# Rescheduling of the next batch's query/key transposes and cross-attention key groups inside the cross-attention loop

A Trainium2 kernel in raw Bass, reviewed for correctness before it was run.

## The reference

~~~python
import numpy as np
import jax
import jax.numpy as jnp
def _softmax(x, axis=-1):
    return jax.nn.softmax(x, axis=axis)
def _gelu(x):
    return jax.nn.gelu(x, approximate=True)
def _silu(x):
    return jax.nn.silu(x)
def _sigmoid(x):
    return jax.nn.sigmoid(x)
def _layernorm(x, axis=-1, eps=1e-05):
    m = jnp.mean(x, axis=axis, keepdims=True)
    v = jnp.var(x, axis=axis, keepdims=True)
    return (x - m) / jnp.sqrt(v + eps)
def _scatter_add(tgt, idx, src, axis=0):
    return tgt.at[idx].add(src)
def _segment_sum(src, seg, n):
    return jax.ops.segment_sum(src, seg, n)
kernel_name = 'mk_decoder_preln_d1_seqx_r2_f2cef7'
def setup_inputs(seed: int=0):
    np.random.seed(seed)
    _w = jnp.asarray
    def _rec_inputs():
        import jax
        import jax.numpy as jnp
        _rk = jax.random.key(seed)
        x = -0.0002928 + 1 * jax.random.normal(jax.random.fold_in(_rk, 1), (8, 224, 512), jnp.float32)
        _lenS = 224 - jax.random.randint(jax.random.fold_in(_rk, 7), (8,), 0, max(1, 224 // 4) + 1, jnp.int32)
        _lenS2 = 750 - jax.random.randint(jax.random.fold_in(_rk, 8), (8,), 0, max(1, 750 // 4) + 1, jnp.int32)
        _ctx_1024P = jax.random.normal(jax.random.fold_in(_rk, 11), (8, 16, 512), jnp.float32)
        _ctx_1024c = jax.random.dirichlet(jax.random.fold_in(_rk, 511), 0.3 * jnp.ones((16,), jnp.float32), (8, 750))
        _ctx_1024t = jnp.einsum('bsk,bkd->bsd', _ctx_1024c, _ctx_1024P)
        _ctx_1024t = _ctx_1024t * jax.lax.rsqrt(jnp.mean(jnp.square(_ctx_1024t)) + 1e-12) * 0.953939
        ctx_1024 = -1.39393e-06 + 0.999914 * (_ctx_1024t + 0.3 * jax.random.normal(jax.random.fold_in(_rk, 611), (8, 750, 512), jnp.float32))
        _validS = jnp.arange(224)[None, :] < _lenS[:, None]
        _validS2 = jnp.arange(750)[None, :] < _lenS2[:, None]
        _causal = jnp.tril(jnp.ones((224, 224), dtype=bool))
        mask_1x1xSxS2_fk0 = jnp.where(jnp.broadcast_to(_validS2[0:1, None, None, :], (1, 1, 224, 750)), 0.0, 1.0).astype(jnp.float32)
        return (x, ctx_1024, mask_1x1xSxS2_fk0)
    x, ctx_1024, mask_1x1xSxS2_fk0 = _rec_inputs()
    def _L0_attn_setup():
        import math
        import jax, jax.numpy as jnp
        import numpy as np
        B, T, C = (2, 1024, 512)
        H, N1, N2, N3 = (16, 6, 4, 6)
        HD = C // H
        def _rotary(T_, hd, dtype):
            inv_freq = 1.0 / 10000.0 ** (jnp.arange(0, hd, 2, dtype=jnp.float32) / hd)
            freqs = jnp.outer(jnp.arange(T_, dtype=jnp.float32), inv_freq)
            return (jnp.cos(freqs)[None, :, None, :].astype(dtype), jnp.sin(freqs)[None, :, None, :].astype(dtype))
        def _apply_rot(x, cos, sin):
            x1, x2 = (x[..., :x.shape[-1] // 2], x[..., x.shape[-1] // 2:])
            return jnp.concatenate([x1 * cos + x2 * sin, -x1 * sin + x2 * cos], axis=-1).astype(x.dtype)
        def _causal_bias(L, S, dtype):
            mask = jnp.triu(jnp.ones((L, S), bool), k=1)
            return jnp.where(mask, jnp.asarray(-jnp.inf, dtype), jnp.asarray(0.0, dtype))
        def _sdpa(q, k, v, scale):
            scores = jnp.einsum('bhtd,bhsd->bhts', q, k) * scale + _causal_bias(q.shape[-2], k.shape[-2], q.dtype)
            return jnp.einsum('bhts,bhsd->bhtd', jax.nn.softmax(scores, axis=-1), v)
        def _hyp_attn(q, k, v, curv):
            eps = 1e-06
            tq = jnp.sqrt(1.0 / curv + jnp.sum(q * q, axis=-1, keepdims=True))
            tk = jnp.sqrt(1.0 / curv + jnp.sum(k * k, axis=-1, keepdims=True))
            inner = jnp.einsum('bhtd,bhsd->bhts', q, k) - tq * jnp.swapaxes(tk, -1, -2)
            arg = jnp.maximum(-curv * inner, 1.0 + 1e-07)
            dis = jnp.sqrt(1.0 / curv) * jnp.arccosh(arg)
            scores = 1.0 / (eps + dis) + _causal_bias(q.shape[-2], k.shape[-2], q.dtype)
            return jnp.einsum('bhts,bhsd->bhtd', jax.nn.softmax(scores, axis=-1), v)
        key = jax.random.key(seed)
        k1, k2, k3 = jax.random.split(key, 3)
        return {'x': jax.random.normal(k1, (B, T, C), jnp.float32), 'qkv_w': jax.random.normal(k2, (3 * C, C), jnp.float32) * C ** (-0.5), 'proj_w': jax.random.normal(k3, (C, C), jnp.float32) * C ** (-0.5), 'proj_b': jnp.zeros((C,), jnp.float32), 'curvature': jnp.ones((1, N2, 1, 1), jnp.float32)}
    _L0_attn_all = _L0_attn_setup()
    _L0_attn_in = {k: v for k, v in _L0_attn_all.items() if k in ('qkv_w', 'proj_w', 'proj_b', 'curvature')}
    del _L0_attn_all
    def _L0_xattn_setup():
        import jax, jax.numpy as jnp
        import numpy as np
        B, T, E, H = (2, 1024, 512, 16)
        key = jax.random.key(seed)
        ks = jax.random.split(key, 8)
        std = 1.0 / np.sqrt(E)
        x = jax.random.normal(ks[0], (B, T, E), dtype=jnp.float32)
        y = jax.random.normal(ks[1], (B, T, E), dtype=jnp.float32)
        mask = jnp.tril(jnp.ones((T, T), dtype=jnp.float32))[None, None]
        Wq = jax.random.normal(ks[2], (E, E), dtype=jnp.float32) * std
        Wk = jax.random.normal(ks[3], (E, E), dtype=jnp.float32) * std
        Wv = jax.random.normal(ks[4], (E, E), dtype=jnp.float32) * std
        Wo = jax.random.normal(ks[5], (E, E), dtype=jnp.float32) * std
        bq = jnp.zeros((E,), jnp.float32)
        bk = jnp.zeros((E,), jnp.float32)
        bv = jnp.zeros((E,), jnp.float32)
        bo = jnp.zeros((E,), jnp.float32)
        return {'x': x, 'y': y, 'mask': mask, 'Wq': Wq, 'bq': bq, 'Wk': Wk, 'bk': bk, 'Wv': Wv, 'bv': bv, 'Wo': Wo, 'bo': bo, 'num_heads': H}
    _L0_xattn_all = _L0_xattn_setup()
    _L0_xattn_in = {k: v for k, v in _L0_xattn_all.items() if k in ('Wq', 'bq', 'Wk', 'bk', 'Wv', 'bv', 'Wo', 'bo')}
    del _L0_xattn_all
    def _L0_ffn_setup():
        import jax, jax.numpy as jnp
        import numpy as np
        H = 8
        KD = 128
        TOPK = 8
        NUM_KEYS = 128
        N_EXPERTS = NUM_KEYS * NUM_KEYS
        N_DIM = 512
        BN_EPS = 1e-05
        def gelu_new(x):
            c = jnp.sqrt(jnp.asarray(2.0 / jnp.pi, x.dtype))
            return 0.5 * x * (1.0 + jnp.tanh(c * (x + 0.044715 * x * x * x)))
        key = jax.random.key(seed)
        ks = jax.random.split(key, 5)
        b, s = (2, 512)
        x = jax.random.normal(ks[0], (b, s, N_DIM), dtype=jnp.float32)
        w_q = jax.random.normal(ks[1], (N_DIM, 2 * H * KD), dtype=jnp.float32) * 0.02
        bn_gamma = jnp.ones((2 * H * KD,), dtype=jnp.float32)
        bn_beta = jnp.zeros((2 * H * KD,), dtype=jnp.float32)
        keys = jax.random.normal(ks[2], (H, NUM_KEYS, 2, KD), dtype=jnp.float32) * 0.02
        down_embed = jax.random.normal(ks[3], (N_EXPERTS, N_DIM), dtype=jnp.float32) * 0.02
        up_embed = jax.random.normal(ks[4], (N_EXPERTS, N_DIM), dtype=jnp.float32) * 0.02
        return {'x': x, 'w_q': w_q, 'bn_gamma': bn_gamma, 'bn_beta': bn_beta, 'keys': keys, 'down_embed': down_embed, 'up_embed': up_embed}
    _L0_ffn_all = _L0_ffn_setup()
    _L0_ffn_in = {k: v for k, v in _L0_ffn_all.items() if k in ('w_q', 'bn_gamma', 'bn_beta', 'keys', 'down_embed', 'up_embed')}
    del _L0_ffn_all
    return {'x': x, 'ctx_1024': ctx_1024, 'mask_1x1xSxS2_fk0': mask_1x1xSxS2_fk0, 'L0_attn_qkv_w': _L0_attn_in['qkv_w'], 'L0_attn_proj_w': _L0_attn_in['proj_w'], 'L0_attn_proj_b': _L0_attn_in['proj_b'], 'L0_attn_curvature': _L0_attn_in['curvature'], 'L0_xattn_Wq': _L0_xattn_in['Wq'], 'L0_xattn_bq': _L0_xattn_in['bq'], 'L0_xattn_Wk': _L0_xattn_in['Wk'], 'L0_xattn_bk': _L0_xattn_in['bk'], 'L0_xattn_Wv': _L0_xattn_in['Wv'], 'L0_xattn_bv': _L0_xattn_in['bv'], 'L0_xattn_Wo': _L0_xattn_in['Wo'], 'L0_xattn_bo': _L0_xattn_in['bo'], 'L0_ffn_w_q': _L0_ffn_in['w_q'], 'L0_ffn_bn_gamma': _L0_ffn_in['bn_gamma'], 'L0_ffn_bn_beta': _L0_ffn_in['bn_beta'], 'L0_ffn_keys': _L0_ffn_in['keys'], 'L0_ffn_down_embed': _L0_ffn_in['down_embed'], 'L0_ffn_up_embed': _L0_ffn_in['up_embed']}
def reference(x, ctx_1024, mask_1x1xSxS2_fk0, L0_attn_qkv_w, L0_attn_proj_w, L0_attn_proj_b, L0_attn_curvature, L0_xattn_Wq, L0_xattn_bq, L0_xattn_Wk, L0_xattn_bk, L0_xattn_Wv, L0_xattn_bv, L0_xattn_Wo, L0_xattn_bo, L0_ffn_w_q, L0_ffn_bn_gamma, L0_ffn_bn_beta, L0_ffn_keys, L0_ffn_down_embed, L0_ffn_up_embed):
    import jax
    import jax.numpy as jnp
    def _L0_attn_ref(x, qkv_w, proj_w, proj_b, curvature):
        import math
        import jax, jax.numpy as jnp
        import numpy as np
        B, T, C = (2, 1024, 512)
        H, N1, N2, N3 = (16, 6, 4, 6)
        HD = C // H
        def _rotary(T_, hd, dtype):
            inv_freq = 1.0 / 10000.0 ** (jnp.arange(0, hd, 2, dtype=jnp.float32) / hd)
            freqs = jnp.outer(jnp.arange(T_, dtype=jnp.float32), inv_freq)
            return (jnp.cos(freqs)[None, :, None, :].astype(dtype), jnp.sin(freqs)[None, :, None, :].astype(dtype))
        def _apply_rot(x, cos, sin):
            x1, x2 = (x[..., :x.shape[-1] // 2], x[..., x.shape[-1] // 2:])
            return jnp.concatenate([x1 * cos + x2 * sin, -x1 * sin + x2 * cos], axis=-1).astype(x.dtype)
        def _causal_bias(L, S, dtype):
            mask = jnp.triu(jnp.ones((L, S), bool), k=1)
            return jnp.where(mask, jnp.asarray(-jnp.inf, dtype), jnp.asarray(0.0, dtype))
        def _sdpa(q, k, v, scale):
            scores = jnp.einsum('bhtd,bhsd->bhts', q, k) * scale + _causal_bias(q.shape[-2], k.shape[-2], q.dtype)
            return jnp.einsum('bhts,bhsd->bhtd', jax.nn.softmax(scores, axis=-1), v)
        def _hyp_attn(q, k, v, curv):
            eps = 1e-06
            tq = jnp.sqrt(1.0 / curv + jnp.sum(q * q, axis=-1, keepdims=True))
            tk = jnp.sqrt(1.0 / curv + jnp.sum(k * k, axis=-1, keepdims=True))
            inner = jnp.einsum('bhtd,bhsd->bhts', q, k) - tq * jnp.swapaxes(tk, -1, -2)
            arg = jnp.maximum(-curv * inner, 1.0 + 1e-07)
            dis = jnp.sqrt(1.0 / curv) * jnp.arccosh(arg)
            scores = 1.0 / (eps + dis) + _causal_bias(q.shape[-2], k.shape[-2], q.dtype)
            return jnp.einsum('bhts,bhsd->bhtd', jax.nn.softmax(scores, axis=-1), v)
        Bx, Tx, Cx = x.shape
        qkv = x @ qkv_w.T
        q, k, v = jnp.split(qkv, 3, axis=-1)
        q = q.reshape(Bx, Tx, H, HD)
        k = k.reshape(Bx, Tx, H, HD)
        v = v.reshape(Bx, Tx, H, HD)
        cos, sin = _rotary(Tx, HD, x.dtype)
        q = _apply_rot(q, cos, sin)
        k = _apply_rot(k, cos, sin)
        q, k, v = (jnp.swapaxes(t, 1, 2) for t in (q, k, v))
        outs = []
        outs.append(_sdpa(q[:, :N1], k[:, :N1], v[:, :N1], 1.0 / math.sqrt(HD)))
        outs.append(_hyp_attn(q[:, N1:N1 + N2], k[:, N1:N1 + N2], v[:, N1:N1 + N2], curvature))
        qn = q[:, N1 + N2:] / jnp.maximum(jnp.linalg.norm(q[:, N1 + N2:], axis=-1, keepdims=True), 1e-12)
        kn = k[:, N1 + N2:] / jnp.maximum(jnp.linalg.norm(k[:, N1 + N2:], axis=-1, keepdims=True), 1e-12)
        outs.append(_sdpa(qn, kn, v[:, N1 + N2:], math.sqrt(HD)))
        y = jnp.concatenate(outs, axis=1)
        y = jnp.swapaxes(y, 1, 2).reshape(Bx, Tx, Cx)
        return y @ proj_w.T + proj_b
    def _L0_xattn_ref(x, y, mask, Wq, bq, Wk, bk, Wv, bv, Wo, bo, num_heads):
        import jax, jax.numpy as jnp
        import numpy as np
        B, T, E, H = (2, 1024, 512, 16)
        Bx, Tq, Emb = x.shape
        Tkv = y.shape[1]
        d = Emb // num_heads
        q = (x @ Wq + bq).reshape(Bx, Tq, num_heads, d)
        k = (y @ Wk + bk).reshape(Bx, Tkv, num_heads, d)
        v = (y @ Wv + bv).reshape(Bx, Tkv, num_heads, d)
        scale = 1.0 / np.sqrt(d).astype(np.float32)
        att = scale * jnp.einsum('bthd,bThd->bhtT', q, k)
        att = att * mask - 10000000000.0 * (1.0 - mask)
        att = jax.nn.softmax(att, axis=-1)
        out = jnp.einsum('bhtT,bThd->bthd', att, v).reshape(Bx, Tq, Emb)
        return out @ Wo + bo
    def _L0_ffn_ref(x, w_q, bn_gamma, bn_beta, keys, down_embed, up_embed):
        import jax, jax.numpy as jnp
        import numpy as np
        H = 8
        KD = 128
        TOPK = 8
        NUM_KEYS = 128
        N_EXPERTS = NUM_KEYS * NUM_KEYS
        N_DIM = 512
        BN_EPS = 1e-05
        def gelu_new(x):
            c = jnp.sqrt(jnp.asarray(2.0 / jnp.pi, x.dtype))
            return 0.5 * x * (1.0 + jnp.tanh(c * (x + 0.044715 * x * x * x)))
        b, n, d = x.shape
        q = jnp.einsum('bnd,de->bne', x, w_q)
        mean = jnp.mean(q, axis=(0, 1))
        var = jnp.var(q, axis=(0, 1))
        q = (q - mean) * jax.lax.rsqrt(var + BN_EPS) * bn_gamma + bn_beta
        q = q.reshape(b, n, 2, H, KD).transpose(2, 0, 1, 3, 4)
        sim = jnp.einsum('pbnhd,hkpd->pbnhk', q, keys)
        sx, ix = jax.lax.top_k(sim[0], TOPK)
        sy, iy = jax.lax.top_k(sim[1], TOPK)
        all_scores = (sx[..., :, None] + sy[..., None, :]).reshape(b, n, H, TOPK * TOPK)
        all_indices = (ix[..., :, None] * NUM_KEYS + iy[..., None, :]).reshape(b, n, H, TOPK * TOPK)
        scores, pk = jax.lax.top_k(all_scores, TOPK)
        indices = jnp.take_along_axis(all_indices, pk, axis=-1)
        wd = down_embed[indices]
        wu = up_embed[indices]
        h = jnp.einsum('bnd,bnhkd->bnhk', x, wd)
        h = gelu_new(h)
        h = jax.nn.softmax(scores, axis=-1) * h
        out = jnp.einsum('bnhk,bnhkd->bnd', h, wu)
        return out
    x = x + _L0_attn_ref(_layernorm(x, axis=-1), L0_attn_qkv_w, L0_attn_proj_w, L0_attn_proj_b, L0_attn_curvature)
    x = x + _L0_xattn_ref(_layernorm(x, axis=-1), ctx_1024, mask_1x1xSxS2_fk0, L0_xattn_Wq, L0_xattn_bq, L0_xattn_Wk, L0_xattn_bk, L0_xattn_Wv, L0_xattn_bv, L0_xattn_Wo, L0_xattn_bo, 16)
    x = x + _L0_ffn_ref(_layernorm(x, axis=-1), L0_ffn_w_q, L0_ffn_bn_gamma, L0_ffn_bn_beta, L0_ffn_keys, L0_ffn_down_embed, L0_ffn_up_embed)
    return x
_drawn_inputs = setup_inputs
def setup_inputs(seed=0):
    import zlib
    import numpy as np
    out = dict(_drawn_inputs(seed))
    spreads = {'L0_attn_proj_b': (0.0, 0.1),
     'L0_attn_curvature': (1.0, 0.6),
     'L0_xattn_bq': (0.0, 0.343),
     'L0_xattn_bk': (0.0, 0.8),
     'L0_xattn_bv': (0.0, 0.1),
     'L0_xattn_bo': (0.0, 0.1),
     'L0_ffn_bn_gamma': (1.0, 0.6),
     'L0_ffn_bn_beta': (0.0, 0.8)}
    factors = {'L0_ffn_w_q': 8.0, 'L0_ffn_keys': 8.0, 'L0_ffn_down_embed': 8.0, 'L0_ffn_up_embed': 8.0}
    for name, (base, spread) in spreads.items():
        noise = np.random.default_rng([zlib.crc32(name.encode()), seed]).standard_normal(out[name].shape)
        drawn = base * np.exp(spread * noise) if base else spread * noise
        out[name] = jnp.asarray(drawn.astype(out[name].dtype))
    for name, factor in factors.items():
        out[name] = (out[name] * factor).astype(out[name].dtype)
    return out
~~~

## The kernel before

This version deadlocked:

~~~text
DeadlockException: Deadlock detected!
simulate(): machine quiescent with 13 timeline(s) still parked — deadlock:
  core 0 I-1215: parked on DeviceAcquire { device: Engine { engine: PE, component: WAIT_STAGE }, role: OTHER, parts: DeviceParts { mask: 65535, mode: 0 } }
  core 0 I-1215: parked on SemWait { wait: SyncWait { sync_type: semaphore, id: 119, ant_name: Some("k_ready"), wait_mode: sem_ge_reg, wait_value: None, wait_reg: Some("PE_tmp_1212") }, receive_overhead_ns: 29 }
  core 0 I-1216: parked on DeviceAcquire { device: Engine { engine: PE, component: WAIT_STAGE }, role: OTHER, parts: DeviceParts { mask: 65535, mode: 0 } }
  core 0 I-1217: parked on DeviceAcquire { device: Engine { engine: PE, component: WAIT_STAGE }, role: OTHER, parts: DeviceParts { mask: 65535, mode: 0 } }
  core 0 I-1218: parked on DeviceAcquire { device: Engine { engine: PE, component: WAIT_STAGE }, role: OTHER, parts: DeviceParts { mask: 65535, mode: 0 } }
  core 0 I-1220: parked on DeviceAcquire { device: Engine { engine: PE, component: WAIT_STAGE }, role: OTHER, parts: DeviceParts { mask: 65535, mode: 0 } }
  core 0 I-16695: parked on SemWait { wait: SyncWait { sync_type: semaphore, id: 164, ant_name: Some("x2_ready"), wait_mode: sem_ge_reg, wait_value: None, wait_reg: Some("SP_tmp_73") }, receive_overhead_ns: 0 }
[cut]
~~~

Parts that the change does not touch are left out, as marked.

~~~python
from contextlib import ExitStack
import concourse.bass as bass
from concourse import mybir
F32 = mybir.dt.float32
U32 = mybir.dt.uint32
ALU = mybir.AluOpType
ACT = mybir.ActivationFunctionType
AX_X = mybir.AxisListType.X
B, S, D = 8, 224, 512
SC = 750
H, HD = 16, 32
N_SDPA, N_HYP, N_COS = 6, 4, 6
N_DOT = N_SDPA + N_COS
HEADS = (*range(N_SDPA), *range(N_SDPA + N_HYP, H), *range(N_SDPA, N_SDPA + N_HYP))
P = 128
KC = D // P
TT = 112
NT = S // TT
CT, NC = 125, SC // 125
HC = SC // 2
HB = 3 * TT
NU = NT * H
HYW = TT + S
LN_EPS = 1e-5
NEG = -3.0e38
SQRT_HD = float(HD) ** 0.5
def spread(ap, axis, n):
    ap = ap.unsqueeze(axis)
    shape = list(ap.shape)
    shape[axis] = n
    return ap.to_broadcast(shape)
class Steps:
    def __init__(self, sem, per):
        self.sem, self.per = sem, per
    def at(self, b, n):
        return b * self.per + n
def self_units():
    return ([(t, h) for t in range(NT) for h in range(N_DOT)]
            + [(t, h) for t in range(NT) for h in range(N_DOT, H)])
UNITS = self_units()
N_SDOT = NT * N_DOT
OUT_FROM, V_FROM, V_SELF = 3, 11, 5
N_NORM = N_COS + N_HYP
NP = NU // 2
NRING = 4
ROOT_AT, LN_AT = 8, 13
RECIP_AT = 15
FRONT_PE = {0: [("turn_in", 0), ("turn_in", 1)],
            **{2 + 2 * j + i: [("qkv", j, i)] for j in range(3 * NT) for i in range(2)},
            **{14 + 2 * g + i: [("keys", g, i)] for g in range(4) for i in range(2)},
            22: [("turn_qk", 0), ("turn_qk", 1)], 23: [("turn_qk", 2)], 24: [("turn_qk", 3)], 25: [("turn_qk", 4)],
            26: [("turn_qk", 5)],
            **{27 + 2 * g + i: [("keys", 4 + g, i)] for g in range(2) for i in range(2)}}
FRONT_DVE = {0: [("act_in", 0), ("act_in", 1)], 2: [("rotate", 0)], 3: [("rotate", 1)],
             4: [("add_squares", 0)], 5: [("rotate", 2), ("add_squares", 1)], 6: [("rotate", 3), ("add_squares", 2)],
             7: [("add_squares", 3), ("close_sums", 0)], 8: [("factors", 0)],
             9: [("scale_qk", 0), ("scale_qk", 1)], 10: [("scale_qk", 2), ("scale_qk", 3)],
             12: [("keys_turned", 0)], 13: [("keys_turned", 1)]}
FRONT_ACT = {4: [("values", 0)], 7: [("values", 1)], 8: [("keys_out", 0)], 9: [("keys_out", 1)],
             10: [("keys_out", 2)], 11: [("keys_out", 3), ("turned", 0)], 12: [("turned", 2), ("turned", 3)],
             13: [("turned", 5)], 14: [("keys_out", 4)], 15: [("keys_out", 5)]}
def build_attention(nc, a, x2_dram):
    with ExitStack() as ctx:
        def sb(name, shape, dt=F32):
            return ctx.enter_context(nc.sbuf_tensor(name, shape, dt))
        def psum(name, shape):
            return ctx.enter_context(nc.psum_tensor(name, shape, F32))
        def sem(name):
            return ctx.enter_context(nc.semaphore(name))
        def steps(name, per):
            return Steps(sem(name), per)
        w_qkv = sb("w_qkv", [P, KC, 3 * D])
        w_proj = sb("w_proj", [P, KC, D])
        w_q = sb("w_q", [P, KC, D])
        w_k = sb("w_k", [P, KC, D])
        w_v = sb("w_v", [P, KC, D])
        w_o = sb("w_o", [P, KC, D])
        proj_b = sb("proj_b", [P, D])
        bv = sb("bv", [P, D])
        bo = sb("bo", [P, D])
        bq = sb("bq", [P, KC])
        bk = sb("bk", [P, KC])
        rot_cos = sb("rot_cos", [TT, NT, HD])
        rot_sin = sb("rot_sin", [TT, NT, HD])
        curv = sb("curv", [P, N_HYP])
        mask = sb("mask", [TT, NT, SC])
        mask_bias = sb("mask_bias", [TT, NT, SC])
        ident = sb("ident", [P, P])
        causal = sb("causal", [TT, S])
        minus_half = sb("minus_half", [TT, NT])
        half = sb("half", [TT, 2 * NT * N_NORM])
        neg_curv = sb("neg_curv", [P, N_HYP])
        inv_curv = sb("inv_curv", [P, N_HYP])
        root_inv_curv = sb("root_inv_curv", [P, N_HYP])
        norm_add = sb("norm_add", [TT, N_NORM])
        factor = sb("factor", [TT, 2 * NT, H])
        x_in = sb("x_in", [TT, NT, D])
        ctx_t = sb("ctx_t", [P, KC, SC])
        k_t = sb("k_t", [P, KC, SC])
        v_c = sb("v_c", [CT, NC, D])
        x_b = sb("x_b", [TT, NT, D])
        x_n_all = sb("x_n", [P, NT, D])
        x_n = x_n_all[0:TT]
        act_t = sb("act_t", [P, KC, S])
        stats = sb("stats", [TT, NT, 6])
        mean_var = sb("mean_var", [TT, NT, 2])
        var_eps = sb("var_eps", [TT, NT])
        rstd = sb("rstd", [TT, NT])
        qk = sb("qk", [TT, 2 * NT, D + P])
        sums = sb("sums", [TT, 2 * NT, N_NORM])
        norms = sb("norms", [TT, 2 * NT, N_NORM])
        v_s = sb("v_s", [TT, NT, D])
        keys_t = sb("keys_t", [P, KC + 1, S])
        q_m = sb("q_m", [P, H + N_HYP, S])
        q_t = sb("q_t", [P, KC, S])
        ring = sb("ring", [TT, NRING, SC])
        flat = ring[:].rearrange("p i n -> p (i n)")
        neg_s = flat[:, 0:3 * S].rearrange("p (i n) -> p i n", i=3)
        prob = flat[:, 3 * S:6 * S].rearrange("p (i n) -> p i n", i=3)
        neg_max = sb("neg_max", [TT, NU])
        rot = sb("rot", [TT, 3, D])
        rot_a = rot[:, 0:2, :]
        rot_b = rot[:, 2, :]
        squares = rot[:, 0:2, N_SDPA * HD:D]
        arg = rot[:].rearrange("p i n -> p (i n)")[:, 0:3 * N_HYP * TT].rearrange("p (i n) -> p i n", i=3)
        hyp = qk[:, 0:3, 0:N_HYP * TT]
        prob_t = sb("prob_t", [P, 2, 2 * HB])
        row_sum = sb("row_sum", [TT, NU])
        inv_sum = sb("inv_sum", [NU, TT])
        head_rows = sb("head_rows", [NU, NT * KC, P])
        x1 = sb("x1", [TT, NT, D])
        x2 = x1
        inv_spread = x_n_all[:].rearrange("p t d -> p (t d)")[:, 0:NT * KC * TT].rearrange("p (t n) -> p t n", t=NT)
        ps_s = [psum(f"ps_s{i}", [P, 2, 512]) for i in range(2)]
        bank = [ps_s[0][:, 0, :], ps_s[0][:, 1, :], ps_s[1][:, 0, :], ps_s[1][:, 1, :]]
        ps_t = [psum(f"ps_t{i}", [P, 512]) for i in range(2)]
        ps_o = [psum(f"ps_o{i}", [P, 512]) for i in range(2)]
        def hyp_part(blocks, t, hh):
            return blocks[:, t:2 * t + 1, hh * TT:(hh + 1) * TT]
        def by_tile(ap):
            return ap.rearrange("p (k n) -> p k n", n=TT)
        def causal_of(t):
            return causal[:, (1 - t) * TT:S]
        passed_dve = sem("passed_dve")
        passed_pool = sem("passed_pool")
        w_k_in = sem("w_k_in")
        w_qkv_in = sem("w_qkv_in")
        weights_in = sem("weights_in")
        tables_in = sem("tables_in")
        x_loaded = steps("x_loaded", 16)
        ctx_loaded = steps("ctx_loaded", 16)
        consts = sem("consts")
        pool_consts = sem("pool_consts")
        var_ready = steps("var_ready", 2)
        rstd_ready = steps("rstd_ready", 2)
        xn_ready = steps("xn_ready", 2 * NT)
        xb_ready = steps("xb_ready", 1)
        in_tr = steps("in_tr", NT)
        in_ready = steps("in_ready", NT)
        act_tr = steps("act_tr", NT)
        act_ready = steps("act_ready", 3 * NT)
        k_done = steps("k_done", 2 * KC)
        k_ready = steps("k_ready", 2 * KC)
        qkv_done = steps("qkv_done", 3 * NT)
        rot_parts = steps("rot_parts", 2 * NT)
        rot_ready = steps("rot_ready", 2 * NT)
        vs_ready = steps("vs_ready", NT)
        sq_ready = steps("sq_ready", 2 * NT)
        sq_used = steps("sq_used", 2 * NT)
        sums_ready = steps("sums_ready", 1)
        norms_ready = steps("norms_ready", 1)
# ... lines 172 to 204 left out
        cpt_ready = steps("cpt_ready", 2 * NU)
        cpv_done = steps("cpv_done", NP)
        x2_ready = steps("x2_ready", NT)
        x2_stored = steps("x2_stored", 16)
# ... lines 209 to 248 left out
        def _(pe):
# ... lines 250 to 271 left out
            def keys_group(b, g, i):
# ... lines 273 to 291 left out
                if i == 1:
                    mm.then_inc(k_done.sem, 1)
            def turn_qk(b, g):
                t, r = g // 3, g % 3
                pe.wait_ge(qk_scaled.sem, qk_scaled.at(b, 2 * t + min(r, 1) + 1))
# ... lines 297 to 306 left out
            def front(b, k):
                for stage, *part in FRONT_PE.get(k, ()):
                    if stage == "turn_in":
                        turn_in(b, *part)
                    elif stage == "qkv":
                        qkv(b, *part)
                    elif stage == "keys":
                        keys_group(b, *part)
                    else:
                        turn_qk(b, *part)
            def hyp_scores(b, g):
                t, hh = g // N_HYP, g % N_HYP
# ... lines 319 to 411 left out
            def middle(b, prev):
# ... lines 413 to 419 left out
                if prev is not None:
                    cross_weigh(prev, NP - 1)
                    turn_sums()
                for g in range(N_HYP, N_HYP * NT):
# ... lines 424 to 463 left out
            def cross(b, following):
                for ready in q2_ready:
                    pe.wait_ge(ready.sem, ready.at(b, KC // 2))
                for p in range(NP + 1):
                    if p < NP:
                        cross_scores(b, p, 0)
                    if p >= 2:
                        cross_weigh(b, p - 2)
                    if p < NP:
                        cross_scores(b, p, 1)
                    if following is not None:
# ... lines 475 to 483 left out
            pe.wait_ge(pool_consts, 3)
            for k in range(2 * NP):
                front(0, k)
            pe.wait_ge(weights_in, 16 * 4)
# ... lines 488 to 491 left out
            cross(B - 1, None)
            cross_weigh(B - 1, NP - 1)
            turn_sums()
            spread_sums(B - 1, 1)
# ... lines 496 to 498 left out
        def _(dve):
# ... lines 500 to 513 left out
            def norm(b, src, k):
# ... lines 515 to 523 left out
                for t in range(NT):
                    nc.vector.tensor_scalar(x_n[:, t, :], src[:, t, :], mean_var[:, t, 0:1], rstd[:, t:t + 1],
                                            ALU.subtract, ALU.mult).then_inc(xn_ready.sem, 1)
            def act_out(b, t, src, turned, ready, n):
                dve.wait_ge(turned.sem, turned.at(b, t + 1))
                nc.vector.tensor_copy(act_t[:, :, t * TT:(t + 1) * TT],
                                      src[:, 0:KC * TT].rearrange("p (c n) -> p c n", c=KC)).then_inc(ready.sem, 1)
# ... lines 531 to 617 left out
                t, hh = g // N_HYP, g % N_HYP
                nk = (t + 1) * TT
                dve.wait_ge(hyp_done.sem, hyp_done.at(b, g + 1))
                nc.vector.tensor_scalar(hyp_part(arg, t, hh), by_tile(bank[hh][0:TT, 0:nk]),
                                        neg_curv[0:TT, hh:hh + 1], 1.0 + 1e-7, ALU.mult, ALU.max)\
                    .then_inc(arg_ready.sem, 1)
            def shift(b, u):
                t, h = UNITS[u]
                nk = (t + 1) * TT
                if u < N_SDOT:
                    dve.wait_ge(s_done.sem, s_done.at(b, u + 1))
                    src = by_tile(bank[u % 2][0:TT, 0:nk])
                else:
                    src = hyp_part(hyp, t, h - N_DOT)
                if u >= 3:
                    dve.wait_ge(p_ready.sem, p_ready.at(b, u - 2))
                dve.sem_inc(passed_dve, 1)
                nc.vector.tensor_tensor_reduce(by_tile(neg_s[:, u % 3, 0:nk]), src,
                                               by_tile(causal_of(t)), -1.0, 3.4e38,
                                               ALU.add, ALU.min, neg_max[:, u:u + 1]).then_inc(s_shifted.sem, 1)
            def turned(b, u):
                t, h = UNITS[u]
                nk = (t + 1) * TT
                dve.wait_ge(p_tr.sem, p_tr.at(b, u + 1))
                if u >= 2:
                    dve.wait_ge(pv_done.sem, pv_done.at(b, u - 1))
                nc.vector.tensor_copy(prob_t[0:TT, u % 2, 0:nk], ps_t[u % 2][0:TT, 0:nk])\
                    .then_inc(pt_ready.sem, 1)
            def middle(b, prev):
                for g in range(N_HYP):
                    hyp_arg(b, g)
                if prev is not None:
                    inverses(prev, 1)
                for g in range(N_HYP, N_HYP * NT):
                    hyp_arg(b, g)
                if prev is not None:
                    outputs(prev, 1)
                for u in range(NU + 3):
                    if u == 7:
                        dve.wait_ge(arg1_ready.sem, arg1_ready.at(b, 1))
                        nc.vector.scalar_tensor_tensor(hyp, arg, -1.0, hyp, ALU.add, ALU.mult)\
                            .then_inc(hyp_sq_ready.sem, 1)
                    if RECIP_AT <= u < RECIP_AT + 6:
                        i = u - RECIP_AT
                        if i == 0:
                            dve.wait_ge(hyp_scaled.sem, hyp_scaled.at(b, 1))
                        part = hyp[:, i // 2, (i % 2) * 2 * TT:(i % 2 + 1) * 2 * TT]
                        nc.vector.reciprocal(part, part)
                        if i % 2 == 1:
                            nc.vector.drain()
                    if prev is not None and u in (OUT_FROM + KC, OUT_FROM + 2 * KC):
                        residual_2(prev, (u - OUT_FROM) // KC - 1)
                    if u >= V_FROM + KC + 1 and (u - V_FROM - 1) % KC == 0 and (u - V_FROM - 1) // KC <= V_SELF:
                        values_out(b, (u - V_FROM - 1) // KC - 1)
                    if u < NU:
                        shift(b, u)
                    if u >= 3:
                        turned(b, u - 3)
                dve.wait_ge(pv_done.sem, pv_done.at(b, NU))
                inverses(b, 0)
                for j in range(V_SELF, NC):
                    values_out(b, j)
                outputs(b, 0)
                dve.wait_ge(xb_ready.sem, xb_ready.at(b, 1))
                dve.wait_ge(x2_stored.sem, x2_stored.at(b, 16))
                for t in range(NT):
                    dve.wait_ge(proj_done.sem, proj_done.at(b, t + 1))
                    nc.vector.tensor_tensor(x1[:, t, :], ps_o[t][0:TT, :], x_b[:, t, :], ALU.add)\
                        .then_inc(x1_ready.sem, 1)
                nc.vector.drain()
                norm(b, x1, 1)
                for t in range(NT):
                    act_out(b, t, ps_t[t], act_tr, act_ready, NT + t + 1)
            def queries_out(b):
                for c in range(1, KC, 2):
                    dve.wait_ge(q2_done.sem, q2_done.at(b, c + 1))
                    nc.vector.tensor_scalar(q_t[:, c, :], bank[c][:, 0:S], bq[:, c:c + 1], None, ALU.add)\
                        .then_inc(q2_ready[1].sem, 1)
            def masked(b, p, part):
                t = cross_unit(2 * p)[0]
                n = 2 * p % NRING
                cols = slice(part * HC, (part + 1) * HC)
                dve.wait_ge(cs_done.sem, cs_done.at(b, 2 * p + part + 1))
                if 2 * p >= NRING and part == 0:
                    dve.wait_ge(cp_tr.sem, cp_tr.at(b, 2 * (2 * p + 2 - NRING)))
                nc.vector.scalar_tensor_tensor(ring[:, n:n + 2, cols], ps_s[0][0:TT, :, 0:HC], 1.0 / SQRT_HD,
                                               spread(mask[:, t, cols], 1, 2), ALU.mult, ALU.mult)\
                    .then_inc(cs_masked.sem, 1)
            def shifted(b, u):
                t = cross_unit(u)[0]
                dve.wait_ge(cs_masked.sem, cs_masked.at(b, u // 2 * 2 + 2))
                dve.sem_inc(passed_dve, 1)
                row = ring[:, u % NRING, :]
                nc.vector.tensor_tensor_reduce(row, row, mask_bias[:, t, :], -1.0, 3.4e38,
                                               ALU.add, ALU.min, neg_max[:, u:u + 1]).then_inc(cs_shifted.sem, 1)
            def cross(b, following):
                if following is not None:
                    dve.wait_ge(x_loaded.sem, x_loaded.at(following, 16))
                    norm(following, x_in, 0)
                queries_out(b)
                for p in range(NP + 1):
                    for part in range(2):
                        if p < NP:
                            masked(b, p, part)
                        if p >= 1:
                            shifted(b, 2 * p - 2 + part)
                    if following is not None:
                        front(following, p)
            dve.wait_ge(x_loaded.sem, 16)
            norm(0, x_in, 0)
            for p in range(NP):
                front(0, p)
            middle(0, None)
            with dve.Fori(0, B - 1) as b:
                cross(b, b + 1)
                middle(b + 1, b)
            cross(B - 1, None)
            inverses(B - 1, 1)
            outputs(B - 1, 1)
            for t in range(NT):
                residual_2(B - 1, t)
        @block.scalar
        def _(act):
            for dst, src in ((mask, a["mask"].rearrange("(t p) s -> p t s", p=TT)),
                             (curv, a["curv"]), (rot_cos, a["rot_cos"].rearrange("(t p) d -> p t d", p=TT)),
                             (rot_sin, a["rot_sin"].rearrange("(t p) d -> p t d", p=TT)),
                             (bk, a["bk"]), (bq, a["bq"]),
                             (proj_b, a["proj_b"].partition_broadcast(P)), (bv, a["bv"].partition_broadcast(P)),
                             (bo, a["bo"].partition_broadcast(P))):
                act.dma_start(dst[:], src).then_inc(tables_in, 16)
            act.sem_inc(x2_stored.sem, 16)
            act.wait_ge(consts, 1)
            nc.scalar.activation(root_inv_curv[:], inv_curv[:], ACT.Sqrt)
            nc.scalar.drain().then_inc(consts, 1)
            def values(b, t):
                j = 3 * t + 2
                act.wait_ge(qkv_done.sem, qkv_done.at(b, j + 1))
                nc.scalar.copy(v_s[:, t, :], bank[2 + j % 2][0:TT, :]).then_inc(vs_ready.sem, 1)
            def keys_out(b, g):
                act.wait_ge(k_done.sem, k_done.at(b, g + 1))
                c, part = g // 2, g % 2
                nc.scalar.activation(k_t[:, c, part * HC:(part + 1) * HC], bank[2 + g % 2][:, 0:HC], ACT.Identity,
                                     bias=bk[:, c:c + 1]).then_inc(k_ready.sem, 1)
            def queries_turned(b, g):
                t, r = g // 3, g % 3
                act.wait_ge(qk_tr.sem, qk_tr.at(b, g + 1))
                src = bank[2 + g % 2]
                cols = slice(t * TT, (t + 1) * TT)
                for i in range(4):
                    rows = slice(HD * i, HD * (i + 1))
                    dst = q_m[rows, i:H:4, cols] if r == 0 else q_m[rows, H + i:H + i + 1, cols]
                    n = KC if r == 0 else 1
                    last = nc.scalar.copy(dst, src[rows, 0:n * TT].rearrange("p (c n) -> p c n", n=TT))
                if r == 2:
                    last = nc.scalar.copy(keys_t[:, KC, cols], src[:, TT:2 * TT])
                last.then_inc(q_turned.sem, 1)
            def front(b, p):
                for stage, part in FRONT_ACT.get(p, ()):
                    if stage == "values":
                        values(b, part)
                    elif stage == "keys_out":
                        keys_out(b, part)
                    else:
                        queries_turned(b, part)
            def middle(b):
                for u in range(NU):
                    t, h = UNITS[u]
                    nk = (t + 1) * TT
                    if u == ROOT_AT:
                        act.wait_ge(hyp_sq_ready.sem, hyp_sq_ready.at(b, 1))
                        nc.scalar.activation(hyp, hyp, ACT.Sqrt).then_inc(hyp_root_ready.sem, 1)
                    if u == LN_AT:
                        act.wait_ge(hyp_sum_ready.sem, hyp_sum_ready.at(b, 1))
                        nc.scalar.activation(hyp, hyp, ACT.Ln).then_inc(hyp_ln_ready.sem, 1)
                    act.wait_ge(s_shifted.sem, s_shifted.at(b, u + 1))
                    if u >= 3:
                        act.wait_ge(p_tr.sem, p_tr.at(b, u - 2))
                    nc.scalar.activation(prob[:, u % 3, 0:nk], neg_s[:, u % 3, 0:nk], ACT.Exp,
                                         bias=neg_max[:, u:u + 1], scale=-1.0,
                                         accum_out=row_sum[:, t * H + h:t * H + h + 1]).then_inc(p_ready.sem, 1)
                for g in (6, 7):
                    keys_out(b, g)
                for c in range(0, KC, 2):
                    act.wait_ge(q2_done.sem, q2_done.at(b, c + 1))
                    nc.scalar.activation(q_t[:, c, :], bank[c][:, 0:S], ACT.Identity, bias=bq[:, c:c + 1])\
                        .then_inc(q2_ready[0].sem, 1)
            def cross_exp(b, u):
                t, h = cross_unit(u)
                act.wait_ge(cs_shifted.sem, cs_shifted.at(b, u + 1))
                row = ring[:, u % NRING, :]
                nc.scalar.activation(row, row, ACT.Exp, bias=neg_max[:, u:u + 1], scale=-1.0,
                                     accum_out=row_sum[:, t * H + h:t * H + h + 1]).then_inc(cp_ready.sem, 1)
            def cross_turned(b, u):
                for i in range(2):
                    act.wait_ge(cp_tr.sem, cp_tr.at(b, 2 * u + i + 1))
                    if u >= 2 and i == 0:
                        act.wait_ge(cpv_done.sem, cpv_done.at(b, u // 2))
                    nc.scalar.copy(prob_t[0:CT, u % 2, i * HB:(i + 1) * HB], ps_t[i][0:CT, 0:HB])\
                        .then_inc(cpt_ready.sem, 1)
            def cross(b, following):
                for p in range(NP + 1):
                    if p >= 1:
                        for u in (2 * p - 2, 2 * p - 1):
                            cross_exp(b, u)
                            if u >= 1:
                                cross_turned(b, u - 1)
                    if following is not None:
                        front(following, p)
                cross_turned(b, NU - 1)
            for p in range(NP):
                front(0, p)
            middle(0)
            with act.Fori(0, B - 1) as b:
                cross(b, b + 1)
                middle(b + 1)
            cross(B - 1, None)
        @block.gpsimd
        def _(pool):
            nc.gpsimd.memset(q_m[:], 0.0)
            nc.gpsimd.memset(ident[:], 0.0)
            nc.gpsimd.memset(head_rows[:], 0.0)
            nc.gpsimd.memset(causal[:], 0.0).then_inc(pool_consts, 1)
            pool.wait_ge(pool_consts, 1)
            nc.gpsimd.affine_select(out=ident[:], in_=ident[:], compare_op=ALU.not_equal, fill=1.0, base=0,
                                    pattern=[[-1, P]], channel_multiplier=1).then_inc(pool_consts, 1)
            nc.gpsimd.affine_select(out=head_rows[:].rearrange("r k (g d) -> r k g d", d=HD),
                                    in_=head_rows[:].rearrange("r k (g d) -> r k g d", d=HD),
                                    compare_op=ALU.not_equal, fill=1.0, base=0,
                                    pattern=[[-4, NT * KC], [-1, 4], [0, HD]], channel_multiplier=1)
            nc.gpsimd.affine_select(out=causal[:], in_=causal[:], compare_op=ALU.is_ge, fill=NEG, base=TT,
                                    pattern=[[-1, S]], channel_multiplier=1).then_inc(pool_consts, 1)
            pool.wait_ge(consts, 2)
            def root(b, k):
                pool.wait_ge(var_ready.sem, var_ready.at(b, k + 1))
                nc.gpsimd.tensor_tensor(rstd[:], var_eps[:], minus_half[:], ALU.pow).then_inc(rstd_ready.sem, 1)
            def front(b):
                root(b, 0)
                for r in range(2 * NT):
                    pool.wait_ge(rot_parts.sem, rot_parts.at(b, r + 1))
                    nc.gpsimd.tensor_tensor(qk[:, r, 0:D], rot_a[:, r % 2, :], rot_b, ALU.add)\
                        .then_inc(rot_ready.sem, 1)
                    pool.wait_ge(rot_ready.sem, rot_ready.at(b, r + 1))
                    heads = qk[:, r, N_SDPA * HD:D]
                    nc.gpsimd.tensor_tensor(squares[:, r % 2, :], heads, heads, ALU.mult).then_inc(sq_ready.sem, 1)
                pool.wait_ge(sums_ready.sem, sums_ready.at(b, 1))
                nc.gpsimd.tensor_tensor(norms[:].rearrange("p r h -> p (r h)"), sums[:].rearrange("p r h -> p (r h)"),
                                        half[:], ALU.pow).then_inc(norms_ready.sem, 1)
            def middle(b, prev):
                pool.wait_ge(arg_ready.sem, arg_ready.at(b, N_HYP * NT))
                pool.sem_inc(passed_pool, 1)
                nc.gpsimd.tensor_scalar(hyp, arg, 1.0, None, ALU.add).then_inc(arg1_ready.sem, 1)
                pool.wait_ge(hyp_root_ready.sem, hyp_root_ready.at(b, 1))
                nc.gpsimd.tensor_tensor(hyp, hyp, arg, ALU.add).then_inc(hyp_sum_ready.sem, 1)
                pool.wait_ge(hyp_ln_ready.sem, hyp_ln_ready.at(b, 1))
                pool.sem_inc(passed_pool, 1)
                for hh in range(N_HYP):
                    part = hyp[:, :, hh * TT:(hh + 1) * TT]
                    last = nc.gpsimd.tensor_scalar(part, part, root_inv_curv[0:TT, hh:hh + 1], 1e-6, ALU.mult, ALU.add)
                last.then_inc(hyp_scaled.sem, 1)
                if prev is not None:
                    pool.wait_ge(x2_ready.sem, x2_ready.at(prev, NT))
                nc.gpsimd.tensor_tensor(x_b[:], x_in[:], spread(proj_b[0:TT, :], 1, NT), ALU.add)\
                    .then_inc(xb_ready.sem, 1)
                root(b, 1)
                nc.gpsimd.tensor_tensor(x_b[:], x1[:], spread(bo[0:TT, :], 1, NT), ALU.add)\
                    .then_inc(x1b_ready.sem, 1)
            front(0)
            middle(0, None)
            with pool.Fori(0, B - 1) as b:
                front(b + 1)
                middle(b + 1, b)
HF = 8
KD = 128
NK = 128
TOP = 8
NF = 2 * HF
TOK = B * S
NTF = TOK // P
QC = 4
QN = TOK // QC
TPB = 2
NG = -(-NTF // TPB)
RING = 6
HU = TOP // 2
SPT = TOP // HU
NV = NTF * SPT
ND = TOP // HU
BN_EPS = 1e-5
PICK = NTF * TOP
def build_norm(nc, x2_dram, acc, xn_all, xn_t, ident):
    with ExitStack() as ctx:
        def sb(name, shape, dt=F32):
            return ctx.enter_context(nc.sbuf_tensor("n_" + name, shape, dt))
        def sem(name):
            return ctx.enter_context(nc.semaphore("n_" + name))
        xn = sb("xn", [P, 2, D])
        stats = sb("stats", [P, 6])
        mean_var = sb("mean_var", [P, 2])
        var_eps = sb("var_eps", [P, 1])
        rstd = sb("rstd", [P, 1])
        minus_half = sb("minus_half", [P, 1])
        ps_t = [ctx.enter_context(nc.psum_tensor(f"n_ps_t{i}", [P, 512], F32)) for i in range(2)]
        x_loaded = sem("x_loaded")
        normed = sem("normed")
        var_ready = sem("var_ready")
        rstd_ready = sem("rstd_ready")
        copied = sem("copied")
        turned = sem("turned")
        turned_out = sem("turned_out")
        half_ready = sem("half_ready")
        x2_v = x2_dram.rearrange("(n p) d -> p n d", p=P)
        block = ctx.enter_context(nc.Block())
        @block.sync
        def _(sp):
            for i in range(2):
                n = slice(0, 2) if i == 0 else slice(2, NTF)
                if i == 1:
                    sp.wait_ge(x_loaded, 16)
                sp.dma_start(acc[:, n, :], x2_v[:, n, :]).then_inc(x_loaded, 16)
        @block.gpsimd
# ... lines 938 to 949 left out
        def _(pe):
            pe.sem_inc(turned, 2)
            with pe.Fori(0, NTF // 2) as i:
                for s in range(2):
                    pe.wait_ge(normed, 2 * i + s + 1)
                    pe.wait_ge(turned_out, 2 * i + s + 1)
                    for c in range(KC):
                        mm = nc.tensor.transpose(ps_t[s][:, c * P:(c + 1) * P], xn[:, s, c * P:(c + 1) * P], ident[:])
                    mm.then_inc(turned, 1)
        @block.vector
        def _(dve):
            def tile(n, s, view):
# ... lines 962 to 966 left out
                dve.wait_ge(copied, n + 1)
                dve.wait_ge(turned, n + 1)
                dve.wait_ge(rstd_ready, n + 1)
                nc.vector.tensor_scalar(xn[:, s, :], view, mean_var[:, 0:1], rstd[:], ALU.subtract, ALU.mult)\
# ... lines 971 to 979 left out
        def _(act):
            act.sem_inc(turned_out, 2)
            with act.Fori(0, NTF // 2) as i:
                for s in range(2):
                    act.wait_ge(turned, 2 * i + s + 1 + 2)
                    nc.scalar.copy(xn_t[:, :, bass.ds((2 * i + s) * P, P)],
                                   ps_t[s][:].rearrange("p (c n) -> p c n", c=KC)).then_inc(turned_out, 1)
def build_experts(nc, a, out, acc, xn_all, xn_t, ident):
    with ExitStack() as ctx:
        def sb(name, shape, dt=F32):
            return ctx.enter_context(nc.sbuf_tensor("e_" + name, shape, dt))
        def psum(name, shape):
            return ctx.enter_context(nc.psum_tensor("e_" + name, shape, F32))
        def sem(name):
            return ctx.enter_context(nc.semaphore("e_" + name))
        rows = sb("rows", [P, RING, HU, 2 * D])
        w_q = sb("w_q", [P, 2, KC, KD])
        keys = sb("keys", [P, 2, NK])
        gamma = sb("gamma", [P, NF])
        beta = sb("beta", [P, NF])
# ... lines 1000 to 1063 left out
        PE_STEPS = {k: [] for k in range(40)}
        DVE_STEPS = {k: [] for k in range(40)}
# ... lines 1066 to 1078 left out
        ACT_STEPS = {9: [("root", 0, 0)], 10: [("affine", 0, 0)], 21: [("root", 1, 0)], 22: [("affine", 1, 0)],
                     35: [("soften", 0, 0)]}
        N_STEPS = 40
        LEAD = 20
        FIRST_TURNS = [0, 3, 6, 8, 10, 13, 16, 18, 20]
# ... lines 1084 to 1109 left out
        def _(sp):
# ... lines 1111 to 1114 left out
            def block_in(head, half):
# ... lines 1116 to 1118 left out
                src = k_v[bass.ds(f, 1)].rearrange("o p n -> (o p) n")
                sp.dma_start(keys[:, half], src).then_inc(w_loaded[half], 16)
            for half in range(2):
                block_in(0, half)
# ... lines 1123 to 1153 left out
        def _(pe):
# ... lines 1155 to 1165 left out
            def match_keys(head, half, g):
# ... lines 1167 to 1170 left out
                for i in group(g):
                    mm = nc.tensor.matmul(ps_m[g % 2][:, (i % TPB) * NK:(i % TPB + 1) * NK],
                                          q_t[:, i * P:(i + 1) * P], keys[:, half, :], start=True, stop=True)
                mm.then_inc(sims_made, 1)
            def steps(head, k):
# ... lines 1176 to 1342 left out
def build(nc, a, out):
    x2_dram = nc.dram_tensor("x2_dram", [TOK, D], F32, kind="Internal").ap()
    build_attention(nc, a, x2_dram)
    with ExitStack() as ctx:
        def sb(name, shape):
            return ctx.enter_context(nc.sbuf_tensor(name, shape, F32))
# ... lines 1349 to 1352 left out
        with ExitStack() as setup:
            ready = setup.enter_context(nc.semaphore("ident_ready"))
# ... lines 1355 to 1363 left out
def kernel(**inputs):
# ... lines 1365 to 1395 left out
    aps = {k: nc.dram_tensor("in_" + k, v.shape, mb.dt.from_np(v.dtype), kind="ExternalInput").ap() for k, v in arrays.items()}
    out = nc.dram_tensor("out_0", (B, S, D), mb.dt.float32, kind="ExternalOutput").ap()
# ... lines 1398 to 1400 left out
~~~

## The change

While cross-attention of batch b runs, the kernel slips the front half of batch b+1 (QKV, rotation, query/key transposes, cross keys) into numbered slots on the tensor, vector and scalar engines. The revision gives every `turn_qk` group its own half-step slot, 22 to 27. Key groups 4 and 5 move to slots 28 to 31, and the scalar engine's evacuations move to match, ending at step 16. The scalar and vector prologues run `NP + 1` steps, so that the first batch covers the longer table.

~~~diff
--- before.py
+++ after.py
@@ -47,19 +47,18 @@
 RECIP_AT = 15
 FRONT_PE = {0: [("turn_in", 0), ("turn_in", 1)],
             **{2 + 2 * j + i: [("qkv", j, i)] for j in range(3 * NT) for i in range(2)},
             **{14 + 2 * g + i: [("keys", g, i)] for g in range(4) for i in range(2)},
-            22: [("turn_qk", 0), ("turn_qk", 1)], 23: [("turn_qk", 2)], 24: [("turn_qk", 3)], 25: [("turn_qk", 4)],
-            26: [("turn_qk", 5)],
-            **{27 + 2 * g + i: [("keys", 4 + g, i)] for g in range(2) for i in range(2)}}
+            **{22 + g: [("turn_qk", g)] for g in range(3 * NT)},
+            **{28 + 2 * g + i: [("keys", 4 + g, i)] for g in range(2) for i in range(2)}}
 FRONT_DVE = {0: [("act_in", 0), ("act_in", 1)], 2: [("rotate", 0)], 3: [("rotate", 1)],
              4: [("add_squares", 0)], 5: [("rotate", 2), ("add_squares", 1)], 6: [("rotate", 3), ("add_squares", 2)],
              7: [("add_squares", 3), ("close_sums", 0)], 8: [("factors", 0)],
              9: [("scale_qk", 0), ("scale_qk", 1)], 10: [("scale_qk", 2), ("scale_qk", 3)],
              12: [("keys_turned", 0)], 13: [("keys_turned", 1)]}
 FRONT_ACT = {4: [("values", 0)], 7: [("values", 1)], 8: [("keys_out", 0)], 9: [("keys_out", 1)],
-             10: [("keys_out", 2)], 11: [("keys_out", 3), ("turned", 0)], 12: [("turned", 2), ("turned", 3)],
-             13: [("turned", 5)], 14: [("keys_out", 4)], 15: [("keys_out", 5)]}
+             10: [("keys_out", 2)], 11: [("keys_out", 3), ("turned", 0)], 12: [("turned", 2)],
+             13: [("turned", 3)], 14: [("turned", 5)], 15: [("keys_out", 4)], 16: [("keys_out", 5)]}
 def build_attention(nc, a, x2_dram):
     with ExitStack() as ctx:
         def sb(name, shape, dt=F32):
             return ctx.enter_context(nc.sbuf_tensor(name, shape, dt))
@@ -724,9 +723,9 @@
                     if following is not None:
                         front(following, p)
             dve.wait_ge(x_loaded.sem, 16)
             norm(0, x_in, 0)
-            for p in range(NP):
+            for p in range(NP + 1):
                 front(0, p)
             middle(0, None)
             with dve.Fori(0, B - 1) as b:
                 cross(b, b + 1)
@@ -823,9 +822,9 @@
                                 cross_turned(b, u - 1)
                     if following is not None:
                         front(following, p)
                 cross_turned(b, NU - 1)
-            for p in range(NP):
+            for p in range(NP + 1):
                 front(0, p)
             middle(0)
             with act.Fori(0, B - 1) as b:
                 cross(b, b + 1)
~~~

## The check

The check is the build for the chip, then a run in the instruction-level simulator with its race detector on. The run must end, and the outputs must be finite and agree with the reference within bounds. The ways it can end:

A. it passes
B. a data race: two accesses to the same memory (SBUF, PSUM or DRAM) that nothing orders, a PSUM bank conflict among them
C. a semaphore race: a wait that different increments can meet, or an increment or clear that is not ordered with a wait and can change what the wait sees
D. deadlock or hang: instructions wait on each other for ever, whether the build finds the cycle, the simulator stops, or the run times out
E. NaN or inf turns up in an output or on the way
F. wrong values: finite, but they differ from the reference by more than the check allows
G. a read of memory that was never written or still holds another tile's data, or an access out of bounds
H. the build refuses the kernel: no space, an operand or instruction that the hardware rules do not allow, or a check of the builder such as low-precision accumulation
I. the chip stops the program with an error

## The review, before the run

**Old stall.** The tensor engine stopped on `k_ready` inside the loop. Slot 22 (step p=11) held `turn_qk` 0 and 1. Group 1 reuses `bank[3]`, last filled by keys group 3, so it needs `keys_out(3)`. The scalar engine does that in `front(following, 11)`, after `cross_turned(b, 20)`, which waits for the transposes of unit 20. Those come after slot 22, so the cycle closes.

**New order, step by step.** Scalar step p runs exp(2p-2), turned(2p-3), exp(2p-1), turned(2p-2), then its front. That front therefore needs the transposes of unit 2p-2 from tensor step p.
- Slot 22, group 0, bank 2: needs `keys_out(2)`, scalar step 10. Safe.
- Slot 23, group 1, bank 3: needs `keys_out(3)`, scalar step 11. Safe only if the transposes of unit 20 come before this odd slot.
- Slot 24, group 2, bank 2: needs `turned` 0, scalar step 11. Safe.
- Slot 25, group 3, bank 3: needs `keys_turned` 0, vector step 12. That follows `masked(12, 1)` and does not need unit 22's transposes. Safe.
- Slot 26, group 4, bank 2: needs `turned` 2, scalar step 12. Safe.
- Slot 27, group 5, bank 3: needs `turned` 3, scalar step 13. Same condition as slot 23, with unit 24.
- Slots 28–29, keys 4: need `keys_turned` 1, vector step 13, fed by slot 26. Safe.
- Slots 30–31, keys 5: need `turned` 5, scalar step 14, fed by slot 27. Safe.
- `keys_out(4)` at step 15 and `keys_out(5)` at step 16 follow slots 29 and 31. Safe.

**Least trusted place.** The tensor engine's lines after `cross_scores(b, p, 1)` are not shown. Two slots per step only make sense if slot 2p and slot 2p+1 are separated by the transposes of unit 2p-2. The old table also relied on that: `turn_qk(2)` at 23 needed `turned` 0 at scalar step 11. If both slots ran before the transposes, slot 23 would hang again.

**Coverage.** The tensor prologue runs `range(2 * NP)`, 0 to 31, and the last entry is 31. The scalar table now ends at 16, and both its prologue and `cross` run 17 steps. The vector table ends at 13, so its extra step is empty. Each key group still increments `k_done` and `k_ready` once per batch, each `turn_qk` group increments `qk_tr` once, and groups 0, 2, 3 and 5 increment `q_turned` once.

**Order within an engine.** Each engine's front items keep their old relative order; only the interleaving with cross work moved. Bank waits keyed by group number stay valid.

**Bank 3 at the hand-over.** `keys_out(5)` now follows exp(30) and exp(31), so the unit 30 and 31 transposes no longer imply that it finished. `hyp_scores` group 3 writes `bank[3]` before `cross_weigh(prev, NP - 1)`, so it needs a wait of its own. The Trainium skill's PSUM page says that a tensor write and a scalar read of one bank and quadrant at once is an error. The prologue never had the implied order, and the old run got past it, so a direct wait is very likely in the shared `middle`.

**k_t reuse.** Chunk 2 is overwritten at scalar steps 15 and 16, later than before, when pairs up to 14 are already scored. Later is safer. The next `cross` waits on `q2_ready`, whose scalar increments follow `keys_out` 6 and 7.

**Other buffers.** `hyp` over `qk` is written after `arg_ready`, which follows every `turn_qk`. The `ring` rows reused by `neg_s` and `prob` are ordered through `hyp_done`. `x_b` waits for `x2_ready`, and `x1` waits for `x2_stored`. Banks 0 and 1 serve cross scores, while the front stays in banks 2 and 3.

**Numerics and shapes.** No arithmetic, operand, shape or layout changes. The remaining doubt is the end of the cross loop and `middle` with a previous batch, which the stalled run never reached.

Chances: A 64%, B 8%, C 3%, D 16%, E 1%, F 5%, G 1%, H 1%, I 1%.

Forecast: A

## The result

The version passed the check. It also gave the right result on a Trainium2 chip.

## Why

**The old stall.** Tensor code, in the order the result implies (lines 475 to 483 are left out), runs slot 22, then the transposes of unit 20, in step p=11. Scalar code in its step 11 runs `cross_exp(b, 21)`, then `cross_turned(b, 20)`, then `front(following, p)`, where `("keys_out", 3)` sits.

The old slot 22 was `[("turn_qk", 0), ("turn_qk", 1)]`. Group 1 takes the bank that keys group 3 filled: `keys_out` and `queries_turned` both index `bank[2 + g % 2]`. It therefore needs `keys_out(3)`. The tensor engine waits at slot 22 for `k_ready`. The scalar engine holds that increment behind `cross_turned(b, 20)`, which waits on `cp_tr` for transposes placed after slot 22.

The printed parking on `k_ready` fits this. It uses `sem_ge_reg`, as a value counted from a loop variable would. Earlier key groups also reuse banks: group 2 at slot 18 needs `keys_out(0)` at scalar step 8, and group 3 at slot 20 needs `keys_out(1)` at step 9. Neither closes a cycle, so group 1 is the fitting cause.

**The new slots.** Scalar step p reaches its front only after the transposes of unit 2p-2, which belong to tensor step p. An even slot can therefore rely on scalar step p-1. An odd slot can rely on scalar step p if those transposes come between the two slots.
- Slot 23 needs `keys_out(3)` from scalar step 11.
- Slot 24 needs `("turned", 0)` from step 11.
- Slot 25 needs `("keys_turned", 0)` from vector step 12. Its `masked` wait, `2 * (2 * p + 2 - NRING)`, reaches only unit 21.
- Slot 26 needs `("turned", 2)` from step 12.
- Slot 27 needs `("turned", 3)` from step 13, an odd slot again.
- Slot 28 needs `("keys_turned", 1)` from vector step 13.
- Slot 30 needs `("turned", 5)` from step 14.

In the other direction, each evacuation comes in a step no earlier than the slot that fills its bank. `("turned", 5)` at step 14 follows slot 27, and `("keys_out", 5)` at step 16 follows slot 31.

**A slip that would break it (not run).** Leaving group 5 in slot 26 while `("turned", 3)` moved to step 13 would rebuild the cycle. Slot 26 precedes unit 24's transposes, and scalar step 13 passes `cross_turned(b, 24)` before its front.

**The prologue.** The scalar table now ends at 16, so `for p in range(NP + 1):` is needed; `cross` already ran `range(NP + 1)`. With `range(NP)`, batch 0 would skip `keys_out(5)`. Its half of chunk 2 in `k_t` would stay unwritten, and `k_ready` could reach at most 7 in batch 0 instead of `2 * KC` = 8 (not run). The tensor prologue's `range(2 * NP)` covers slots 0 to 31, and the table ends at 31. The vector engine's extra step finds no entry.

**Writes to `k_t`.** `keys_out(4)` and `keys_out(5)` overwrite chunk 2 later than before. By scalar step 15 the exponentials of unit 29 are done, so pairs 0 to 14 have been scored.

**Hand-over of bank 3.** `hyp_scores` writes banks that the front used, and `keys_out(5)` now runs late. The wait that guards this is in a part left out. The race detector's silence shows that the accesses were ordered, not by which line.

**Not settled.** The order inside the tensor loop is inferred from the old stall and the new pass. The instruction named in the stall is not tied by print to `turn_qk`.

## On a chip

The check counts a PSUM bank conflict among the data races, and none was reported. The Trainium skill's PSUM page says that two engines on one bank and quadrant at once raise an error on the chip, which does not arbitrate. The chip run gave the right result, but how many runs or which timings it covered is not shown.

## The review in hindsight

The forecast of A was right. The deciding step was the table of slots against scalar steps. It gave the rule that a scalar front "needs the transposes of unit 2p-2 from tensor step p", then found that only slots 23 and 27 lean on the same step's scalar work. It named the unprinted order of the tensor loop as the one condition, and it checked that both scalar loops reach step 16.

One argument there is weaker than it reads. "The old table also relied on that" cites slot 23 of a schedule that, by the review's own account, stalled at slot 22 inside the loop. The old run is therefore no evidence that slot 23 works; it shows only how the table was laid out. The pass supplied that evidence.

The bank 3 point was kept as "very likely" with the guard unprinted. That was the right weight: the race-free run shows that the accesses were ordered, though not by which wait.

## What to carry to other kernels

When work is slotted between the steps of another loop on several engines, write down for each slot which release of its buffer it needs, and which step of the releasing engine that is. Then list what that engine must pass before it gets there: a wait on anything that the slot's own engine issues later is a cycle. When a schedule table grows by a step, check that every loop that walks it, prologues included, reaches the last entry.
